# Post-norm transformer layer: rotary attention, then two groups of routed experts

A Trainium2 kernel in Tile, and a series of changes to it. Each change is traced through the code, then its result is given.

The kernel runs one layer over 8 sequences of 1024 tokens: projections from high and low fp32r splits, rotary rotation, attention, then two groups of 32 experts with two experts per token. For each batch, operand and half, `rotate` makes three bf16 parts, `store_parts` writes them to the DRAM tiles `qd` and `kd`, and `load_stack` reads them back four heads at a time into a ring of three `qs` and `ks` tiles. Batch 0 is prepared in a prologue, with the parts of half 0 in the four `w4` slots and those of half 1 in the six `ptp` slots, which open after the weight-loading pool `wload` has closed. Matmuls write PSUM, ScalarE and VectorE evacuate it, and `load` keeps the DMAs of `nc.sync` in program order. The framework assigns slots at first writes and adds the semaphores between tile accesses, while `InOrder.pinned` also keeps the prologue's compute instructions in program order.

## The inputs

The reference program's inputs, by name, type and shape:

~~~text
L0_attn_x: float32 [8, 1024, 256]
L0_attn_Wq: float32 [256, 256]
L0_attn_bq: float32 [256]
L0_attn_Wk: float32 [256, 256]
L0_attn_bk: float32 [256]
L0_attn_Wv: float32 [256, 256]
L0_attn_bv: float32 [256]
L0_attn_Wo: float32 [256, 256]
L0_attn_bo: float32 [256]
L0_ffn_router_w0: float32 [256, 32]
L0_ffn_wg0: float32 [32, 256, 128]
L0_ffn_wu0: float32 [32, 256, 128]
L0_ffn_wd0: float32 [32, 128, 256]
L0_ffn_router_w1: float32 [256, 32]
L0_ffn_wg1: float32 [32, 256, 128]
L0_ffn_wu1: float32 [32, 256, 128]
L0_ffn_wd1: float32 [32, 128, 256]
~~~

## The kernel

This version passes the check below. Parts that the changes do not touch are left out, as marked.

~~~python
from collections import defaultdict
from contextlib import ExitStack, nullcontext
import numpy as np
import concourse.bass as bass
import concourse.tile as tile
from concourse import mybir
from concourse.bass import ds, ts
from concourse.masks import make_identity
from concourse._compat import with_exitstack
F32 = mybir.dt.float32
F32R = mybir.dt.float32r
BF16 = mybir.dt.bfloat16
I32 = mybir.dt.int32
U32 = mybir.dt.uint32
AF = mybir.ActivationFunctionType
ALU = mybir.AluOpType
AX = mybir.AxisListType
P = 128
B, L, D = 8, 1024, 256
H, DH = 16, 16
E, HID, TOPK = 32, 128, 2
NG = H // 4
NTB = L // P
NT = B * NTB
NV = B * 2 * NG
CAP = B * L
BLK = 128
NBLK = B * L * TOPK // BLK + E
LEVELS = (2, 4, 6, 7, 8)
DONE = {b: (b * L * TOPK + E * (BLK - 1)) // BLK for b in LEVELS}
EARLY = ((B - 1) * L * TOPK - E * (BLK - 1)) // BLK
RUN = NBLK - E // 2
NOWHERE = 1 << 22
EPS = 1e-5
SPB = 2 * NG * NTB
NS = B * SPB
LEAD = 5
FIRST = 3
DMA = 4
MAX, TABLES, TAIL, MAKE, SCATTER, PARTS = range(6)
RATES = {"pe": (0.28, 0.7), "dve": (0.14, 0.8), "act": (0.2, 0.8), "pool": (1.25, 1.5)}
LAST_RATES = {**RATES, "dve": (0.28, 0.8)}
END_RATES = {"pe": (0.4, 0.7), "dve": (1.0, 1.0), "act": (0.3, 0.8), "pool": (1.25, 1.5)}
BLOCK_RATES = {"pe": (0.35, 0.7), "dve": (0.42, 0.8), "act": (0.4, 0.8), "pool": (0.31, 1.1)}
PINNED = True
KQ = 96
QPARTS = (0, 1, 2, 0, 1, 0)
KPARTS = (0, 0, 0, 1, 1, 2)
def bc(ap, axis, n):
    ap = ap.unsqueeze(axis)
    shape = list(ap.shape)
    shape[axis] = n
    return ap.to_broadcast(shape)
@with_exitstack
def postln_attn_moe_kernel(ctx: ExitStack, tc: tile.TileContext, x, xt, w, small, bo, wgu0, wd0, wgu1, wd1,
                           rope, out):
    nc = tc.nc
    PSUM = bass.MemoryType.PSUM
    const = ctx.enter_context(tc.tile_pool(name="const", bufs=1))
    dram = ctx.enter_context(tc.tile_pool(name="dram", bufs=1, space=bass.MemoryType.DRAM))
    xs = [dram.tile([E * CAP, D], F32, name=f"xs{g}") for g in range(2)]
    md = [dram.tile([E * CAP, 2], F32, name=f"md{g}") for g in range(2)]
    yk = [dram.tile([2 * B * L + NBLK * BLK, D], F32, name=f"yk{g}") for g in range(2)]
    yd = dram.tile([B * L, D], F32, name="yd")
    qd = [dram.tile([H, 2, 6, DH // 2, L], BF16, name=f"qd{i}") for i in range(2)]
    kd = [dram.tile([H, 2, 6, DH // 2, L], BF16, name=f"kd{i}") for i in range(2)]
    avd = [dram.tile([H, 32, L], F32, name=f"avd{i}") for i in range(2)]
    rzd = [dram.tile([P, 64], F32, name=f"rzd{i}") for i in range(2)]
    xv = x.rearrange("b l d -> (b l) d").rearrange("(t p) d -> p t d", p=P)
    ydv = yd.rearrange("(t p) d -> p t d", p=P)
    order = tc.keep_in_program_order
    def load(dst, src):
        return order(nc.sync.dma_start(dst, src))
    class InOrder:
        pinned = False
        def __init__(self, engine):
            self.engine, self.last = engine, {}
        def __getattr__(self, name):
            f = getattr(self.engine, name)
            def traced(*a, **k):
                i = f(*a, **k)
                self.last.pop("other", None)
                self.last["other"] = i.ins
                return order(i) if InOrder.pinned else i
            return traced
    pe, act, dve, gps = (InOrder(e) for e in (nc.tensor, nc.scalar, nc.vector, nc.gpsimd))
    def scatter_rows(kind, out, rows, src):
        last = [i for k, i in gps.last.items() if k != kind]
        with tc.issue_after(last[-1]) if last else nullcontext():
            ins = nc.gpsimd.indirect_dma_start(out=out[:, :], out_offset=bass.IndirectOffsetOnAxis(ap=rows, axis=0),
                                               in_=src, in_offset=None).ins
        gps.last.pop(kind, None)
        gps.last[kind] = ins
        return ins
    ident = const.tile([P, P], F32, name="ident")
    make_identity(nc, ident)
    epsc = const.tile([P, 1], F32, name="epsc")
    nc.vector.memset(epsc, EPS)
    iota_e = const.tile([P, E], F32, name="iota_e")
    nc.gpsimd.iota(iota_e, pattern=[[1, E]], base=0, channel_multiplier=0,
                   allow_small_or_imprecise_dtypes=True)
    iota_p = const.tile([P, 1], F32, name="iota_p")
    nc.gpsimd.iota(iota_p, pattern=[[1, 1]], base=0, channel_multiplier=1,
                   allow_small_or_imprecise_dtypes=True)
    count = const.tile([P, 2 * E], F32, name="count")
    nc.vector.memset(count, 0.0)
    make, attn, after, rest, final = (ExitStack() for _ in range(5))
    def pool(stack, name, bufs, side="left", **kw):
        return stack.enter_context(tc.tile_pool(name=name, bufs=bufs, side=side, **kw))
    t2, t4 = pool(rest, "t2", 3, "right"), pool(rest, "t4", 4, "right")
    t1, w4 = pool(after, "t1", 1, "right"), pool(after, "w4", 4, "right")
    a1, a2, a3 = (pool(attn, f"a{i}", i, "right") for i in (1, 2, 3))
    qs, ks, vt, free = [None] * 3, [None] * 3, [None] * 2, {}
    def ring(stack, i):
        r = pool(stack, f"ring{i}", 1, "right")
        qs[i] = r.tile([KQ + 3, 4, 512], BF16, name=f"qs{i}")
        ks[i] = r.tile([KQ + 3, 2, 4, 512], BF16, name=f"ks{i}")
    def values_of(stack, i):
        vt[i] = pool(stack, f"vt{i}", 1, "right").tile([P, NTB, H, DH + 1], F32, name=f"vt{i}")
    ring(attn, (NV - 1) % 3)
    values_of(attn, (B - 1) % 2)
    for step, what, i in ((NS - NTB, ring, (NV - 2) % 3), (NS - 2 * NTB, ring, (NV - 3) % 3),
                          (SPB * (B - 1), values_of, B % 2)):
        free[step] = ExitStack()
        what(free[step], i)
    wpool = pool(make, "wpool", 1)
    cs = wpool.tile([P, 2, L], F32, name="cs")
    wqT, wkT = ([wpool.tile([P, 2, 2, P], F32R, name=f"w{n}T{i}") for i in range(2)] for n in "qk")
    wvT = [wpool.tile([P, 2, D], F32R, name=f"wvT{i}") for i in range(2)]
    bqc = wpool.tile([P, 2], F32, name="bqc")
    bkc = wpool.tile([P, 2], F32, name="bkc")
    zero = wpool.tile([P, D], F32, name="zero")
    nowhere = wpool.tile([P, E, 2], F32, name="nowhere")
    identb = a1.tile([P, P], BF16, name="identb")
    nc.vector.tensor_copy(identb, ident)
    woT = [t1.tile([P, 2, D], F32R, name=f"woT{i}") for i in range(2)]
    wr = t1.tile([P, 2, 2 * E], F32, name="wr")
    bob = t1.tile([P, D], F32, name="bob")
    iota_k = t1.tile([P, 2], F32, name="iota_k")
    nc.gpsimd.iota(iota_k, pattern=[[1, 2]], base=0, channel_multiplier=0,
                   allow_small_or_imprecise_dtypes=True)
    onesb = t1.tile([P, P], BF16, name="onesb")
    nc.vector.memset(onesb, 1.0)
    before = t1.tile([P, P], BF16, name="before")
    nc.gpsimd.memset(before, 1.0)
    nc.gpsimd.affine_select(out=before, in_=before, compare_op=ALU.is_gt, fill=0.0, base=0,
                            pattern=[[1, P]], channel_multiplier=-1)
    iota_t = t1.tile([P, NT], F32, name="iota_t")
    nc.gpsimd.iota(iota_t, pattern=[[2 * P, NT]], base=0, channel_multiplier=2,
                   allow_small_or_imprecise_dtypes=True)
    p1 = pool(after, "p1", 3, space=PSUM)
    p2 = pool(attn, "p2", 2, space=PSUM)
    pa = pool(attn, "pa", 1, space=PSUM)
    w4k = pool(make, "w4k", 2)
    xp = pool(make, "xp", 2)
    rp = pool(make, "rp", 3)
    def ps2(name):
        return p2.tile([P, 2, 512], F32, tag="p2", name=name)
    def bank(name, dt=F32):
        return p1.tile([P, 512], dt, tag="p1", name=name)
    xin = {}
    def load_x(b, half):
        xin[b, half] = w4k.tile([P, 2, 512], F32, tag="xin", name=f"xin{b}_{half}")
        load(xin[b, half], xt[b, half])
    def split(hi, lo, src):
        act.copy(hi, src)
        dve.tensor_tensor(lo, src, hi, ALU.subtract)
    av = pa.tile([P, 512], F32, name="av")
    nc.vector.memset(av, 0.0)
    wload = ExitStack()
    wl = pool(wload, "wload", 1)
    wn = wl.tile([P, 4, 2, D], F32, name="wn")
    nc.scalar.dma_start(wn[:, 0:2], w[:, 0:2])
    for half in range(2):
        load_x(0, half)
    sm = wl.tile([P, 6], F32, name="sm")
    nc.scalar.dma_start(sm, small[:, 0:6])
    load(cs, rope)
    nc.scalar.dma_start(wn[:, 2:4], w[:, 2:4])
    bo1 = wl.tile([P, D], F32, name="bo1")
    load(bo1, bo.partition_broadcast(P))
    load(wr.rearrange("p c e -> p (c e)"), small[:, 6:])
    nc.vector.tensor_copy(bkc, sm[:, 0:2])
    nc.vector.tensor_copy(bqc, sm[:, 2:4])
    def split_weights(*which):
        for n in which:
            dst = (wkT, wqT, wvT, woT)[n]
            split(*(t if n >= 2 else t.rearrange("p c a m -> p c (a m)") for t in dst), wn[:, n])
    bvr = wl.tile([P, 2, P], F32, name="bvr")
    nc.vector.memset(bvr, 1.0)
    for c in range(2):
        nc.vector.tensor_scalar_mul(bvr[:, c, :], bvr[:, c, :], sm[:, 4 + c : 5 + c])
    def output_bias():
        ps = ps2("psbo")
        for c in range(2):
            pe.matmul(ps[:, 0, 0:D], bvr[:, c, :], wn[:, 3, c, :], start=(c == 0), stop=(c == 1))
        dve.tensor_tensor(bob, bo1, ps[:, 0, 0:D], ALU.add)
    for i in range(3):
        nc.gpsimd.memset(ks[i][KQ : KQ + 3], 1.0)
    for v in vt:
        nc.gpsimd.memset(v[:, :, :, DH:], 1.0)
    nc.gpsimd.memset(zero, 0.0)
    nc.gpsimd.memset(nowhere[:, :, 0], float(NOWHERE))
    nc.gpsimd.memset(nowhere[:, :, 1], 0.0)
    def zeros(g, q):
        def first(a):
            return a.rearrange("(e n) d -> n e d", e=E)[0:P]
        load(first(xs[g])[:, ts(q, 8), :], bc(zero, 1, 8))
        if q == 0:
            load(first(md[g]), nowhere)
    xT, raw, pt = {}, {}, {}
    def products(out, lhs, rhs, part):
        steps = [(i, j, c) for i, j in ((0, 0), (0, 1), (1, 0)) for c in range(2)]
        for n, (i, j, c) in enumerate(steps):
            if n % part == 0:
                yield int(n > 0), dict(pe=0.64)
            pe.matmul(out, lhs(i, c), rhs(j, c), start=n == 0, stop=n == len(steps) - 1)
    def split_x(b, half, eng):
        x = xin.pop((b, half))
        hi, lo = xT[b, half] = [xp.tile([P, 2, 512], F32R, tag=f"xT{i}", name=f"xT{b}_{half}_{i}") for i in range(2)]
        for c in range(2):
            yield 1, dict(act=0.5)
            act.copy(hi[:, c, :], x[:, c, :])
        for c in range(2):
            yield 1, dict(pool=1.2)
            eng.tensor_tensor(lo[:, c, :], x[:, c, :], hi[:, c, :], ALU.subtract)
    def project_qk(b, op, half):
        r = raw[b, op, half] = rp.tile([P, 2, 512], F32, tag="raw", name=f"raw{b}_{op}_{half}")
        x = xT[b, half]
        w, bias = ((wqT, bqc), (wkT, bkc))[op]
        for a in range(2):
            yield 1, dict(bank=1)
            ps = bank(f"psqk{b}_{op}_{half}_{a}")
            yield from products(ps, lambda i, c: w[i][:, c, a, :], lambda j, c: x[j][:, c, :], 3)
            yield 0, dict(act=0.57, bank=-1)
            act.activation(r[:, a, :], ps, AF.Identity, bias=bias[:, a : a + 1])
    def project_v(b, half):
        x = xT[b, half]
        for t in (0, 2):
            yield 1, dict(bank=1)
            ps = bank(f"psv{b}_{half}_{t}").rearrange("p (t d) -> p t d", t=2)
            for k in range(2):
                yield k, {}
                yield from products(ps[:, k, :], lambda i, c: x[i][:, c, ts(t + k, P)], lambda j, c: wvT[j][:, c, :], 6)
            yield 0, dict(act=0.48, bank=-1)
            act.copy(vt[b % 2][:, ds(half * 4 + t, 2), :, 0:DH], ps.rearrange("p t (h i) -> p t h i", h=H))
    def rotate(b, op, half, eng):
        r = raw.pop((b, op, half))
        t = w4k.tile([P, 2, 512], F32, tag="rt", name=f"rt{b}_{op}_{half}")
        if b or half:
            parts = [ptp.tile([P, 2, 512], BF16, tag="pt", name=f"pt{b}_{op}_{half}_{i}") for i in range(3)]
        else:
            both = [w4.tile([P, 2, 2, 512], BF16, tag="w4", name=f"pt{b}_{op}_{half}_{i}") for i in range(2)]
            parts = [both[0][:, 0], both[0][:, 1], both[1][:, 0]]
        h, m, l = pt[b, op, half] = parts
        cos, sin = (cs[:, i, ts(half, 512)] for i in range(2))
        for dst, by in ((t, sin), (r, cos)):
            for a in range(2):
                yield 0, dict(pool=1.22)
                eng.tensor_tensor(dst[:, a, :], r[:, a, :], by, ALU.mult)
        for a, sign in ((0, ALU.subtract), (1, ALU.add)):
            for dst in (h, r):
                yield 0, dict(pool=1.22)
                eng.tensor_tensor(dst[:, a, :], r[:, a, :], t[:, 1 - a, :], sign)
        for dst, a, b in ((m, r, h), (r, r, h), (l, r, m)):
            yield 0, dict(pool=2.1)
            eng.tensor_tensor(dst, a, b, ALU.subtract)
    def store_parts(b, op, half, heads=range(H), queue=nc.sync):
        src = pt[b, op, half]
        dst, parts = ((qd, QPARTS), (kd, KPARTS))[op]
        rows = ds(heads.start * 8, len(heads) * 8)
        for i in sorted(range(6), key=lambda i: parts[i]):
            order(queue.dma_start(dst[b % 2][heads.start : heads.stop, half, i],
                                  src[parts[i]][rows].rearrange("p a t -> p (a t)")))
    def unit(v):
        b, i = divmod(v, 2 * NG)
        return b, *divmod(i, NG)
    def load_stack(v, op):
        b, half, g = unit(v)
        src, dst = ((qd, qs[v % 3]), (kd, ks[v % 3]))[op]
        for i in range(2) if op else (half,):
            load(dst[0:KQ, i] if op else dst[0:KQ],
                 src[b % 2][ts(g, 4), i].rearrange("h b i (a t) -> (b i a) h t", a=2))
    negm = {}
    def max_tile(m):
        v, k = divmod(m, 2 * NTB)
        t, j = divmod(k, 4)
        if k == 0:
            negm[v] = a2.tile([P, 4, NTB // 2], F32, tag="negm", name=f"negm{v}")
        ps = ps2(f"psm{v}_{k}")
        for c in range(2):
            pe.matmul(ps[:, c, :], qs[v % 3][0:KQ, j, ts(t, P)],
                      ks[v % 3][0:KQ, c, j, :], start=True, stop=True)
        dve.tensor_reduce(negm[v][:, j, t : t + 1], ps.rearrange("p a n -> p (a n)"), AX.X,
                          ALU.max, negate=True)
    def finish_max(v):
        yield 0, {}
        n = negm.pop(v)
        p = a2.tile([P, 3, 4, NTB // 2], BF16, tag="negp", name=f"negp{v}")
        yield 0, dict(dve=0.1)
        dve.tensor_copy(p[:, 0], n)
        yield 1, dict(dve=0.2)
        dve.tensor_tensor(p[:, 1], n, p[:, 0], ALU.subtract)
        dve.tensor_tensor(n, n, p[:, 0], ALU.subtract)
        yield 1, dict(dve=0.1)
        dve.tensor_tensor(p[:, 2], n, p[:, 1], ALU.subtract)
        yield 2, dict(pe=0.06, bank=1)
        ps = bank(f"psn{v}", BF16)[0:48, 0:P]
        pe.transpose(ps, p.rearrange("p s j t -> p (s j t)"), identb)
        yield 0, dict(act=0.16, bank=-1)
        nm = a2.tile([48, P], BF16, tag="nm", name=f"nm{v}")
        act.copy(nm, ps)
        load(qs[v % 3][KQ : KQ + 3].rearrange("s j (t p) -> s (j t) p", p=P), nm)
    es = {}
    def score(v, c, j, wide):
        if j == 0:
            es[v, c] = a3.tile([P, 4, 512], F32, tag="es", name=f"es{v}_{c}")
        if wide and j % 2:
            return
        n = 2 if wide else 1
        name = f"pss{v}_{c}_{j}"
        ps = ps2(name) if wide else bank(name).rearrange("p (n q) -> p n q", n=1)
        for i in range(n):
            pe.matmul(ps[:, i, :], ks[v % 3][:, c // 4, j + i, ts(c % 4, P)], qs[v % 3][:, j + i, :], start=True, stop=True)
        act.activation(es[v, c][:, j : j + n, :], ps, AF.Exp, scale=DH ** -0.5)
    def values(v, c):
        b, half, g = unit(v)
        e = es.pop((v, c))
        for j in range(4):
            pe.matmul(av[ds(32 * j, DH + 1), :], vt[b % 2][:, c, 4 * g + j, :], e[:, j, :],
                      start=(c == 0), stop=(c == NTB - 1))
    def keep_values(v, c):
        b, half, g = unit(v)
        if c == NTB - 1:
            ev = a2.tile([P, 512], F32, tag="ev", name=f"ev{v}")
            act.copy(ev, av)
            left["act"] = min(left["act"] - 0.48, 0)
            load(avd[b % 2][ts(g, 4), :, ts(half, 512)], ev)
    def inverse_std(eng, v, r, t, nb, mv):
        mean, var = mv[:, :, 0], mv[:, :, 1]
# ... lines 341 to 345 left out
        yield 0, dict(dve=0.2)
        eng.tensor_scalar(r.bitcast(I32), t.bitcast(I32), -1.0, float(0x5F3759DF), op0=ALU.mult, op1=ALU.add)
        for i in range(3):
            yield 0, dict(dve=0.2)
# ... lines 350 to 352 left out
            yield 0, dict(dve=0.2)
            eng.scalar_tensor_tensor(r, t, 1.5, r, op0=ALU.add, op1=ALU.mult)
        yield 0, dict(dve=0.2)
        eng.scalar_tensor_tensor(nb, mean, -1.0, r, op0=ALU.mult, op1=ALU.mult)
    NH = NTB // 2
    S = 2 * NH
    def tail(b, half):
        nm = f"{b}_{half}"
        tiles = ds(b * NTB + half * NH, NH)
        def small(pool, shape, tag, dt=F32):
            return pool.tile(shape, dt, tag=tag, name=f"{tag}{nm}")
        side, on = (gps, "pool") if b < B - 1 else (dve, "dve")
        def cost(us):
            return {on: us * (2 if on == "pool" else 1)}
# ... lines 367 to 504 left out
        if last:
            flow(SCATTER, 2 * (NS + 1 + EARLY), scatter(b, rows, mt, spos, (1,)))
    def scatter(b, rows, mt, spos, groups):
        yield 1, {}
        for g in groups:
# ... lines 510 to 522 left out
    upto, same = (t1.tile([E2, E2], F32, name=n) for n in ("upto", "same"))
    grp = t1.tile([E2, 2, P], F32, name="grp")
    iota_b, ind, pos = (t1.tile([E2, NBLK], F32, name=n) for n in ("iota_b", "ind", "pos"))
    base_e, round_up = (t1.tile([E2, 1], F32, name=n) for n in ("base_e", "round_up"))
# ... lines 527 to 542 left out
    table, used = {}, []
    def numbers(nm, what, src, n, row, dst):
        yield 1, dict(pe=0.5, bank=1)
        ps = bank(f"pst{nm}{what}")[:, 0 : 2 * NBLK].rearrange("p (g n) -> p g n", g=2)
        for g in range(len(dst)):
            pe.matmul(ps[:, g, 0:n], grp[:, g, :], src[:, 0:n], start=True, stop=True)
        yield 0, dict(dve=0.5, bank=-1)
        for g, (d, i) in enumerate(dst):
            dve.tensor_scalar(d, ps[row, g, i:n], *{"e": (1.0 / CAP, 0.0), "r": (1.0, 0.0), "o": (1.0, float(BLK))}[what],
                              op0=ALU.mult, op1=ALU.add)
    def tables(level):
        last = level == len(LEVELS) - 1
        cols = t1.tile([E2, 8], F32, tag="cols", name=f"cols{level}")
        cnt, nb, ends, first, off, lim = (cols[:, i : i + 1] for i in range(6))
        nbi = t1.tile([E2, 1], I32, tag="nbi", name=f"nbi{level}")
        upto_now = t1.tile([E2, 1], F32, tag=f"used{level % 2}", name=f"used{level}")
        t, i, p = (t1.tile([E2, NBLK], F32, tag=f"r{i}", name=f"r{level}_{i}") for i in range(3))
# ... lines 560 to 580 left out
        dve.tensor_copy(ends, ps)
        dve.tensor_tensor(first, ends, nb if used else upto_now, ALU.subtract)
        if used:
            dve.tensor_tensor(off, first, used[-1], ALU.subtract)
        yield 0, dict(dve=0.6)
        dve.tensor_scalar(t, iota_b, ends, None, op0=ALU.is_ge)
        dve.tensor_scalar(p, iota_b, off if used else first, float(BLK), op0=ALU.subtract, op1=ALU.mult)
        yield 0, dict(dve=0.6)
        dve.scalar_tensor_tensor(i, iota_b, first, t, op0=ALU.is_ge, op1=ALU.subtract)
        dve.tensor_tensor(p, p, i, ALU.mult)
        if level:
            yield 0, dict(dve=0.6)
            dve.tensor_tensor(ind, ind, i, ALU.add)
            dve.tensor_tensor(pos, pos, p, ALU.add)
        used.append(upto_now)
        if level == len(LEVELS) - 2:
            yield 0, dict(dve=0.6)
            dve.tensor_scalar(i, ind, base_e, None, op0=ALU.mult)
            dve.tensor_tensor(t, i, pos, ALU.add)
            for what, src, row in (("e", i, 0), ("r", t, 32)):
                yield from numbers(level, what, src, EARLY, slice(row, row + 1), [(table["br"][row : row + 1, 0:EARLY], 0)])
        if last:
            yield 0, dict(dve=0.6)
            dve.tensor_scalar(lim, cnt, float(-BLK), 0.0, op0=ALU.add, op1=ALU.max)
            dve.tensor_scalar(t, pos, lim, None, op0=ALU.min)
            dve.tensor_tensor(pos, pos, t, ALU.subtract)
            yield 0, dict(dve=0.6)
            dve.scalar_tensor_tensor(pos, ind, float(-BLK), pos, op0=ALU.mult, op1=ALU.add)
            yield 0, dict(dve=0.6)
            dve.tensor_scalar(i, ind, base_e, None, op0=ALU.mult)
            dve.tensor_tensor(t, i, t, ALU.add)
            def places(tab, row):
                return [(tab[row, EARLY:NBLK], EARLY), (tab[row, NBLK : 2 * NBLK], 0)]
            for what, src, tab, row in (("e", i, table["br"], slice(0, 1)), ("r", t, table["br"], slice(32, 33)),
                                        ("o", pos, table["o"], slice(0, P))):
                yield from numbers(level, what, src, NBLK, row, places(tab, row))
            yield 0, dict(dve=0.2)
            dve.tensor_copy(table["run"], table["o"][0:1, RUN : 2 * NBLK : NBLK])
    todo = defaultdict(list)
    def at(step, task):
        todo[step].append(task)
    flows, now = [], [-1 << 20]
    left = defaultdict(float, bank=1)
    def flow(priority, slot, gen):
        f = [priority, slot, {}, gen]
        flows.append(f)
        flows.sort(key=lambda f: f[0])
        advance(f, max(slot, now[0]))
    def advance(f, slot):
        try:
            gap, f[2] = next(f[3])
            f[1] = slot + gap
        except StopIteration:
            flows[:] = [i for i in flows if i is not f]
    def run(slot, rates):
        now[0] = slot
        for e, (rate, most) in rates.items():
            left[e] = min(left[e] + rate, most)
        while True:
            for f in list(flows):
                need = f[2]
                if need.get("bank", 0) > 0 and f[0] > MAX and flows[0][0] == MAX:
                    continue
                if f[1] <= slot and all(left[e] > 0 for e, t in need.items() if t > 0 and (f[0] > MAX or e == "bank")):
                    for e, t in need.items():
                        left[e] -= t
                    for e in ("dve", "act"):
                        left[e] += need.get("pe", 0)
                    advance(f, slot)
                    break
            else:
                return
    def make_parts(b, op, half):
        yield from rotate(b, op, half, gps)
        yield DMA // 2, {}
        store_parts(b, op, half)
        if (b, op, half) == (B - 1, 0, 1):
            make.close()
    def make_qkv(b):
        for half in range(2):
            yield from split_x(b, half, gps)
            yield 2, {}
        for op, half in ((1, 0), (1, 1), (0, 0), (0, 1)):
            yield from project_qk(b, op, half)
            flow(PARTS, 0, make_parts(b, op, half))
            if op == 0:
                yield from project_v(b, half)
    for b in range(1, B):
        s0 = SPB * (b - 1) if b > 1 else -NTB - LEAD
        for half in range(2 if b > 1 else 0):
            at(s0 - 10 + half, lambda b=b, h=half: load_x(b, h))
        at(s0 - 6 * (b > 1), lambda b=b: flow(MAKE, -1 << 20, make_qkv(b)))
    for step, stack in free.items():
        at(step, stack.close)
    for v in range(2, NV):
        for op in (1, 0):
            at(NTB * (v - 2) + (FIRST if v % (2 * NG) == 0 else 0), lambda v=v, o=op: load_stack(v, o))
    for v in range(NV):
        at(NTB * v - LEAD - 1, lambda v=v: flow(MAX, 2 * (NTB * v - LEAD), finish_max(v)))
    for b in range(B):
        for half in range(2):
            step = SPB * b + NG * NTB * (half + 1) + 1
            at(step, lambda b=b, h=half, s=step: flow(TAIL, 2 * s, tail(b, h)))
    def through(gen):
        for _ in gen:
            pass
    InOrder.pinned = True
    split_weights(0, 1)
    for half in range(2):
        through(split_x(0, half, dve))
    for op, half in ((1, 0), (0, 0), (1, 1), (0, 1)):
        through(project_qk(0, op, half))
        through(rotate(0, op, half, gps if (op, half) == (0, 0) else dve))
        if (op, half) == (0, 0):
            split_weights(2, 3)
            output_bias()
            wload.close()
            ptp = pool(make, "ptp", 6)
    for half in range(2):
        load_x(1, half)
        through(project_v(0, half))
    InOrder.pinned = False
    store_parts(0, 1, 0, range(4))
    store_parts(0, 0, 0, range(4), nc.scalar)
    store_parts(0, 1, 1, range(4))
    for op in (1, 0):
        load_stack(0, op)
    for op, half in ((1, 0), (1, 1), (0, 0)):
        store_parts(0, op, half, range(4, H))
    for op in (1, 0):
        load_stack(1, op)
    store_parts(0, 0, 1)
    for i in range(8):
        g, q = divmod(i, 4)
        at(8 * i, lambda g=g, q=q: zeros(g, q))
    weights = ((wgu0, wd0), (wgu1, wd1))
    wts = [[None, None], [None, None]]
    def open_weights(stack, g, i, side):
        shape, n = (([P, E, 2, 2, HID], 2), ([P, E, D], 4))[i]
        t = wts[g][i] = pool(stack, f"we{g}_{i}", 1, side).tile(shape, F32, name=f"we{g}_{i}")
        if i == 0:
            t = t.rearrange("p e i j f -> p e (i j f)")
        return [lambda q=q: load(t[:, ts(q, n)], weights[g][i][:, ts(q, n)]) for q in range(E // n)]
    mp, ex = {}, [ExitStack() for _ in range(2)]
    st, expert, row0 = {}, {}, {}
    xload = []
    AHEAD = 4
    def registers(engine, row, g, n, top, into, after):
        with tc.issue_after(after) if after is not None else nullcontext():
            _, v = nc.values_load_multi_w_load_instructions(
                table["br"][row : row + 1, ds(g * NBLK + n, AHEAD)], engines=[engine], min_val=0, max_val=top,
                skip_runtime_bounds_check_because="the table holds no others")
        for i in range(AHEAD):
            into[g, n + i] = v[i]
    def fetch(g, n):
# ... lines 736 to 740 left out
        xb = mp[4].tile([P, D], F32, tag="xb", name=f"xb{g}_{n}")
        mb = mp[9].tile([P, 2], F32, tag="mb", name=f"mb{g}_{n}")
        for dst, src in ((xb, xs), (mb, md)):
            ld = load(dst, src[g][ds(r0, BLK), :])
            if g == 0 and n < EARLY:
                tc.declare_no_dep(ld.ins, group="late", reason="these blocks were full before")
# ... lines 747 to 749 left out
    def turn(g, n):
        xb, mb = st[g, n]
        ps = banks("px", f"px{g}_{n}")[:, 0 : 2 * BLK].rearrange("p (j n) -> p j n", j=2)
        for j in range(2):
            order(nc.tensor.transpose(ps[:, j, :], xb[:, j:D:2], ident))
        xbT = mp[2].tile([P, 2, BLK], F32, tag="xbT", name=f"xbT{g}_{n}")
        order(nc.vector.tensor_copy(xbT, ps))
        i = g * NBLK + n
        to = mp[9].tile([P, 1], I32, tag="to", name=f"to{g}_{n}")
        if g == 0 and n < EARLY:
            order(nc.vector.tensor_copy(to, mb[:, 0:1]))
        else:
            a = mp[2].tile([P, 1], F32, tag="a", name=f"a{g}_{n}")
            order(nc.vector.scalar_tensor_tensor(a, iota_p, table["o"][:, i : i + 1], table["far"],
                                                 op0=ALU.is_lt, op1=ALU.mult))
            order(nc.vector.tensor_tensor(a, a, mb[:, 0:1], ALU.add))
            order(nc.vector.scalar_tensor_tensor(to, iota_p, float(2 * B * L + n * BLK), a, op0=ALU.add, op1=ALU.min))
        st[g, n] = [xbT, mb, to]
    def up(g, n):
# ... lines 769 to 774 left out
        for j in range(2):
            mm = order(nc.tensor.matmul(pgu[:, 0 : 2 * HID], xbT[:, j, :],
                                        wgu[:, ds(e, 1), :, j, :].rearrange("p e i f -> p (e i) f"),
                                        start=(j == 0), stop=(j == 1)))
        if n % AHEAD == AHEAD - 1 and n + 1 not in (RUN, NBLK):
            registers(mybir.EngineType.PE, 0, g, n + 1, E - 1, expert, mm.ins)
        h = mp[2].tile([P, HID], F32, tag="h", name=f"h{g}_{n}")
        order(nc.scalar.activation(h, pgu[:, 0:HID], AF.Silu))
        order(nc.vector.tensor_tensor(h, h, pgu[:, HID : 2 * HID], ALU.mult))
        st[g, n].append(h)
    def turn_h(g, n):
        h = st[g, n][3]
        ps = banks("ph", f"ph{g}_{n}")[:, 0:BLK]
        order(nc.tensor.transpose(ps, h, ident))
        hT = mp[2].tile([P, BLK], F32, tag="hT", name=f"hT{g}_{n}")
        order(nc.scalar.copy(hT, ps))
        st[g, n].append(hT)
    def down(g, n):
        _, mb, to, _, hT = st.pop((g, n))
        e = expert.pop((g, n))
        pyt = banks("py", f"py{g}_{n}")[:, 0:D]
        order(nc.tensor.matmul(pyt, hT, wts[g][1][:, ds(e, 1), :].rearrange("p e f -> p (e f)"), start=True,
                               stop=True))
        yb = mp[3].tile([P, D], F32, tag="yb", name=f"yb{g}_{n}")
        order(nc.scalar.activation(yb, pyt, AF.Copy, scale=mb[:, 1:2]))
# ... lines 800 to 806 left out
    BEFORE = 16
    def behind_run(g):
        return nc.values_load(table["run"][:, g : g + 1], min_val=0, max_val=BLK,
                              skip_runtime_bounds_check_because="a number of a block's rows")
    def group(g, between):
        def blocks(start, stop, between=lambda n: None):
            for n in range(start, stop + 7):
                for lag, stage in ((0, fetch), (5, up), (3, turn), (6, turn_h), (7, down)):
                    if start <= n - lag < stop:
                        stage(g, n - lag)
                between(n)
        more = []
        def also(n):
            if n == RUN - BEFORE:
                more.append(behind_run(g))
            between(n)
# ... lines 823 to 830 left out
    def open_tables():
        kp = pool(ctx, "kp", 1)
        table["far"] = kp.tile([P, 1], F32, name="far")
        nc.gpsimd.memset(table["far"], float(NOWHERE))
        table["br"] = kp.tile([33, 2 * NBLK], I32, name="br")
        table["run"] = kp.tile([1, 2], I32, name="run")
        table["o"] = kp.tile([P, 2 * NBLK], BF16, name="tab")
    def open_experts():
        for n in (2, 3, 4, 9):
            mp[n] = pool(ctx, f"m{n}", n)
        for i, part in enumerate(open_weights(ex[0], 0, 0, "left")):
            at(NS - 2 * SPB // NG + 2 + i, part)
    def open_down():
        for i, part in enumerate(open_weights(ex[0], 0, 1, "left")):
            at(NS - NTB + 2 + i // 2, part)
# ... lines 846 to 849 left out
    def tasks(step):
        for task in todo.pop(step, []):
            task()
# ... lines 853 to 886 left out
    def banks(tag, name):
        if own:
            return own[tag].tile([P, 512], F32, tag=tag, name=name)
        return ring5.tile([P, 512], F32, tag="ring", name=name)
# ... lines 891 to 912 left out
    fp = ctx.enter_context(tc.tile_pool(name="fp", bufs=1))
    f3 = ctx.enter_context(tc.tile_pool(name="f3", bufs=6))
    f4 = ctx.enter_context(tc.tile_pool(name="f4", bufs=4))
    acc = fp.tile([P, NT, D], F32, name="acc")
    ov = out.rearrange("b l d -> (b l) d").rearrange("(t p) d -> p t d", p=P)
    CT = 2
    NF = NT // CT
    EVERY = 2.7
    LATE = NF // 2
    part = {}
    def rows_in(g, i, pool):
        if g == 0:
            load(acc[:, ts(i, CT), :], ydv[:, ts(i, CT), :])
        r = part[g, i] = pool.tile([P, CT, 2, D], F32, tag="r", name=f"r{g}_{i}")
        ld = load(r.rearrange("p t k d -> p t (k d)"),
                  yk[g][0 : 2 * B * L].rearrange("(t p k) d -> p t (k d)", p=P, k=2)[:, ts(i, CT), :])
        b = next(b for b in LEVELS if i * CT < b * NTB)
        if g and b < B:
            tc.declare_no_dep(ld.ins, group=f"behind{b}", reason="these tokens' rows are all of the blocks before")
            tc.add_to_no_dep_group(f"read{b}", ld.ins)
    def group_rows(i):
        return acc[:, ts(i, CT), :]
    def finish(i0, n):
        t0 = i0 * CT
        n *= CT
        mv = f4.tile([P, n, 2], F32, tag="mv", name=f"mvf{i0}")
        st = f4.tile([P, n, 6], F32, tag="bst", name=f"bstf{i0}")
# ... lines 940 to 945 left out
        v, r, t, nb = (f4.tile([P, n], F32, tag=f"is{k}", name=f"isf{i0}_{k}") for k in range(4))
# ... lines 947 to 952 left out
    def store(i):
        yield 0, {}
        load(ov[:, ts(i, CT), :], group_rows(i))
    S1 = now[0] + 16
    def pair(g, i, eng):
        r = part[g, i]
        paired.append((g, i))
        yield 0, dict(dve=0.6) if eng is dve else dict(pool=1.2)
        eng.tensor_tensor(r[:, :, 0, :], r[:, :, 0, :], r[:, :, 1, :], ALU.add)
    def add(g, i):
        yield 0, dict(dve=0.6)
        rows = group_rows(i)
        dve.tensor_tensor(rows, rows, part.pop((g, i))[:, :, 0, :], ALU.add)
        if g and i < LATE and i % 4 == 3:
            flow(TAIL, 0, finish(i - 3, 4))
# ... lines 968 to 974 left out
    def combine():
        for k, (n, g, i) in enumerate(seq):
            if (g, i) in behind:
                return
            yield max(0, S1 + n - now[0]), {}
            rows_in(g, i, f3)
            if k >= 2:
                yield from pair(*seq[k - 2][1:], gps)
            if k >= 3:
                yield from add(*seq[k - 3][1:])
    GROUP_RATES = {"dve": (0.75, 1.0), "act": (0.8, 1.0), "pool": (0.6, 1.3)}
    flow(MAKE, S1, combine())
    InOrder.pinned = True
    def between(n):
        run(S1 + n, GROUP_RATES)
    group(1, between)
    ex[1].close()
    fr = ctx.enter_context(tc.tile_pool(name="fr", bufs=NF - LATE))
# ... lines 993 to 995 left out
    def moments(i):
        rows = group_rows(i)
        mv = late[i] = fr.tile([P, CT, 2], F32, tag="mv", name=f"mvl{i}")
        st = fr.tile([P, CT, 6], F32, tag="bst", name=f"bstl{i}")
        for j in range(CT):
            dve.bn_stats(st[:, j, :], rows[:, j, :])
        for j in range(CT):
            dve.bn_aggr(mv[:, j, :], st[:, j, :])
        act.activation(mv[:, :, 1], mv[:, :, 1], AF.Sqrt, bias=epsc)
    def norm(i):
        rows, mv = group_rows(i), late.pop(i)
        nb = fr.tile([P, CT], F32, tag="nb", name=f"nbl{i}")
        dve.reciprocal(mv[:, :, 1], mv[:, :, 1])
        dve.scalar_tensor_tensor(nb, mv[:, :, 0], -1.0, mv[:, :, 1], op0=ALU.mult, op1=ALU.mult)
        for j in range(CT):
            act.activation(rows[:, j, :], rows[:, j, :], AF.Identity, bias=nb[:, j : j + 1], scale=mv[:, j, 1:2])
# ... lines 1012 to 1024 left out
def rope_table():
    inv = np.float32(1.0) / np.float32(10000.0) ** (np.arange(0, DH, 2, dtype=np.float32) / np.float32(DH))
    freqs = np.outer(inv, np.arange(L, dtype=np.float32))
    rows = np.stack([np.cos(freqs), np.sin(freqs)], axis=1).astype(np.float32)
    return np.ascontiguousarray(np.tile(rows, (H, 1, 1)))
def kernel_arrays(inputs):
    def a(name):
        return np.asarray(inputs["L0_" + name])
    def columns(v):
        return v.reshape(H, 2, DH // 2).transpose(0, 2, 1).reshape(P, 2)
# ... lines 1035 to 1053 left out
def kernel(**inputs):
    import concourse.bacc as _bacc
    from concourse.bass_utils import run_bass_kernel_spmd as _run
    nc = _bacc.Bacc("TRN2", target_bir_lowering=False, num_devices=1)
    arrays = kernel_arrays(inputs)
    args = [nc.dram_tensor(name, a.shape, mybir.dt.from_np(a.dtype), kind="ExternalInput").ap()
            for name, a in arrays.items()]
    args.append(nc.dram_tensor("out_0_dram", (B, L, D), F32, kind="ExternalOutput").ap())
    with tile.TileContext(nc) as tc:
        postln_attn_moe_kernel(tc, *args)
    r = _run(nc, [arrays], core_ids=[0])
    return r.results[0]["out_0_dram"]
~~~

## The check

Each version is built for the chip and then run in the instruction-level simulator with its race detector on. The run must end, and the outputs must be finite and agree with the reference within bounds. A version can fail by a data race (a PSUM bank conflict among them), a semaphore race, a deadlock, NaN or inf, wrong values, a read of memory that it has not written, or a refusal by the build. The simulator fills memory that was never written with NaN and refuses most reads of bytes that still belong to an earlier tile. Tile gives a tile its slot at its first write; tiles of one tag take their slots in the order in which the code first writes them, while other ready work may be reordered; a deadlock over slots is found when the kernel is built.

## Change 1, to the kernel above

~~~diff
--- before.py
+++ after.py
@@ -163,8 +163,8 @@
         xin[b, half] = w4k.tile([P, 2, 512], F32, tag="xin", name=f"xin{b}_{half}")
         load(xin[b, half], xt[b, half])
     def split(hi, lo, src):
-        act.copy(hi, src)
-        dve.tensor_tensor(lo, src, hi, ALU.subtract)
+        nc.scalar.copy(hi, src)
+        nc.vector.tensor_tensor(lo, src, hi, ALU.subtract)
     av = pa.tile([P, 512], F32, name="av")
     nc.vector.memset(av, 0.0)
     wload = ExitStack()
@@ -186,15 +186,17 @@
         for n in which:
             dst = (wkT, wqT, wvT, woT)[n]
             split(*(t if n >= 2 else t.rearrange("p c a m -> p c (a m)") for t in dst), wn[:, n])
-    bvr = wl.tile([P, 2, P], F32, name="bvr")
-    nc.vector.memset(bvr, 1.0)
-    for c in range(2):
-        nc.vector.tensor_scalar_mul(bvr[:, c, :], bvr[:, c, :], sm[:, 4 + c : 5 + c])
     def output_bias():
+        bvc = sm[:, 4:6]
+        wof = wn[:, 3]
+        bvr = wl.tile([P, 2, P], F32, name="bvr")
+        nc.vector.memset(bvr, 1.0)
+        for c in range(2):
+            nc.vector.tensor_scalar_mul(bvr[:, c, :], bvr[:, c, :], bvc[:, c : c + 1])
         ps = ps2("psbo")
         for c in range(2):
-            pe.matmul(ps[:, 0, 0:D], bvr[:, c, :], wn[:, 3, c, :], start=(c == 0), stop=(c == 1))
-        dve.tensor_tensor(bob, bo1, ps[:, 0, 0:D], ALU.add)
+            nc.tensor.matmul(ps[:, 0, 0:D], bvr[:, c, :], wof[:, c, :], start=(c == 0), stop=(c == 1))
+        nc.vector.tensor_tensor(bob, bo1, ps[:, 0, 0:D], ALU.add)
     for i in range(3):
         nc.gpsimd.memset(ks[i][KQ : KQ + 3], 1.0)
     for v in vt:
@@ -247,7 +249,7 @@
     def rotate(b, op, half, eng):
         r = raw.pop((b, op, half))
         t = w4k.tile([P, 2, 512], F32, tag="rt", name=f"rt{b}_{op}_{half}")
-        if b or half:
+        if b:
             parts = [ptp.tile([P, 2, 512], BF16, tag="pt", name=f"pt{b}_{op}_{half}_{i}") for i in range(3)]
         else:
             both = [w4.tile([P, 2, 2, 512], BF16, tag="w4", name=f"pt{b}_{op}_{half}_{i}") for i in range(2)]
@@ -265,13 +267,12 @@
         for dst, a, b in ((m, r, h), (r, r, h), (l, r, m)):
             yield 0, dict(pool=2.1)
             eng.tensor_tensor(dst, a, b, ALU.subtract)
-    def store_parts(b, op, half, heads=range(H), queue=nc.sync):
+    def store_parts(b, op, half, heads=range(H)):
         src = pt[b, op, half]
         dst, parts = ((qd, QPARTS), (kd, KPARTS))[op]
         rows = ds(heads.start * 8, len(heads) * 8)
         for i in sorted(range(6), key=lambda i: parts[i]):
-            order(queue.dma_start(dst[b % 2][heads.start : heads.stop, half, i],
-                                  src[parts[i]][rows].rearrange("p a t -> p (a t)")))
+            load(dst[b % 2][heads.start : heads.stop, half, i], src[parts[i]][rows].rearrange("p a t -> p (a t)"))
     def unit(v):
         b, i = divmod(v, 2 * NG)
         return b, *divmod(i, NG)
@@ -684,13 +685,12 @@
     def through(gen):
         for _ in gen:
             pass
-    InOrder.pinned = True
     split_weights(0, 1)
     for half in range(2):
-        through(split_x(0, half, dve))
+        through(split_x(0, half, nc.vector))
     for op, half in ((1, 0), (0, 0), (1, 1), (0, 1)):
         through(project_qk(0, op, half))
-        through(rotate(0, op, half, gps if (op, half) == (0, 0) else dve))
+        through(rotate(0, op, half, nc.gpsimd if (op, half) == (0, 0) else nc.vector))
         if (op, half) == (0, 0):
             split_weights(2, 3)
             output_bias()
@@ -699,13 +699,11 @@
     for half in range(2):
         load_x(1, half)
         through(project_v(0, half))
-    InOrder.pinned = False
-    store_parts(0, 1, 0, range(4))
-    store_parts(0, 0, 0, range(4), nc.scalar)
-    store_parts(0, 1, 1, range(4))
+    for op, half, n in ((1, 0, 4), (1, 1, 4), (1, 0, H), (0, 0, 4)):
+        store_parts(0, op, half, range(4) if n == 4 else range(4, H))
     for op in (1, 0):
         load_stack(0, op)
-    for op, half in ((1, 0), (1, 1), (0, 0)):
+    for op, half in ((1, 1), (0, 0)):
         store_parts(0, op, half, range(4, H))
     for op in (1, 0):
         load_stack(1, op)
~~~

The change lets the prologue's instructions run unpinned, puts every batch-0 rotation's parts in `w4` tiles, builds `bvr` inside `output_bias` and issues all `store_parts` DMAs from `nc.sync` in a new order. Two things are to be checked: whether `ptp` takes over `wload`'s bytes only after their last readers, and whether each `w4` slot's release depends on no `nc.sync` store queued behind one that needs it.

`wload` holds `wn` (8192 bytes per partition), `bo1` and `bvr` (1024 each) and the small `sm`. The `split_weights` calls and `output_bias()` read them, all traced before `wload.close()`, and `ptp = pool(make, "ptp", 6)` opens afterwards. A tile's release depends on every access to it, so this place holds.

Under `if b:` each batch-0 rotation takes two `w4` tiles, and `w4` has 4 slots. Rotations `(1, 0)` and `(0, 0)` fill them. The fifth tile, `pt0_1_1_0`, is first written as `h` in the loop `for dst in (h, r):` of rotation `(1, 1)`, and needs a release.

`load` keeps this order on `nc.sync`: key half 0 heads 0–3, key half 1 heads 0–3, key half 0 heads 4–15, query half 0 heads 0–3, and later heads 4–15. The second store reads `pt0_1_1_0`, so it waits for that write. The key half 0 tiles are held until the third store and the query tiles until later ones, all queued behind the second. The write waits for a slot, the slot for a store, and that store for the write.

Verdict: it deadlocks.

Result: the version deadlocked.

~~~text
DeadlockException: Deadlock detected!
Tile pt0_1_1_0_341 (needed by I-347, InstTensorTensor from kernel.py::266) is waiting for a slot of tag 'w4' of pool 'w4' (bufs=4); all of that tag's slots are held by pt0_0_0_0_294, pt0_0_0_1_295, pt0_1_0_0_263, pt0_1_0_1_264.
If the tiles on a line above must be live at the same time, raise bufs= for their tag or give some of them another tag.
  line 1060, in kernel: with tile.TileContext(nc) as tc:
~~~

## Change 2, to the kernel above

~~~diff
--- before.py
+++ after.py
@@ -163,8 +163,8 @@
         xin[b, half] = w4k.tile([P, 2, 512], F32, tag="xin", name=f"xin{b}_{half}")
         load(xin[b, half], xt[b, half])
     def split(hi, lo, src):
-        act.copy(hi, src)
-        dve.tensor_tensor(lo, src, hi, ALU.subtract)
+        nc.scalar.copy(hi, src)
+        nc.vector.tensor_tensor(lo, src, hi, ALU.subtract)
     av = pa.tile([P, 512], F32, name="av")
     nc.vector.memset(av, 0.0)
     wload = ExitStack()
@@ -186,15 +186,17 @@
         for n in which:
             dst = (wkT, wqT, wvT, woT)[n]
             split(*(t if n >= 2 else t.rearrange("p c a m -> p c (a m)") for t in dst), wn[:, n])
-    bvr = wl.tile([P, 2, P], F32, name="bvr")
-    nc.vector.memset(bvr, 1.0)
-    for c in range(2):
-        nc.vector.tensor_scalar_mul(bvr[:, c, :], bvr[:, c, :], sm[:, 4 + c : 5 + c])
     def output_bias():
+        bvc = sm[:, 4:6]
+        wof = wn[:, 3]
+        bvr = wl.tile([P, 2, P], F32, name="bvr")
+        nc.vector.memset(bvr, 1.0)
+        for c in range(2):
+            nc.vector.tensor_scalar_mul(bvr[:, c, :], bvr[:, c, :], bvc[:, c : c + 1])
         ps = ps2("psbo")
         for c in range(2):
-            pe.matmul(ps[:, 0, 0:D], bvr[:, c, :], wn[:, 3, c, :], start=(c == 0), stop=(c == 1))
-        dve.tensor_tensor(bob, bo1, ps[:, 0, 0:D], ALU.add)
+            nc.tensor.matmul(ps[:, 0, 0:D], bvr[:, c, :], wof[:, c, :], start=(c == 0), stop=(c == 1))
+        nc.vector.tensor_tensor(bob, bo1, ps[:, 0, 0:D], ALU.add)
     for i in range(3):
         nc.gpsimd.memset(ks[i][KQ : KQ + 3], 1.0)
     for v in vt:
@@ -265,13 +267,12 @@
         for dst, a, b in ((m, r, h), (r, r, h), (l, r, m)):
             yield 0, dict(pool=2.1)
             eng.tensor_tensor(dst, a, b, ALU.subtract)
-    def store_parts(b, op, half, heads=range(H), queue=nc.sync):
+    def store_parts(b, op, half, heads=range(H)):
         src = pt[b, op, half]
         dst, parts = ((qd, QPARTS), (kd, KPARTS))[op]
         rows = ds(heads.start * 8, len(heads) * 8)
         for i in sorted(range(6), key=lambda i: parts[i]):
-            order(queue.dma_start(dst[b % 2][heads.start : heads.stop, half, i],
-                                  src[parts[i]][rows].rearrange("p a t -> p (a t)")))
+            load(dst[b % 2][heads.start : heads.stop, half, i], src[parts[i]][rows].rearrange("p a t -> p (a t)"))
     def unit(v):
         b, i = divmod(v, 2 * NG)
         return b, *divmod(i, NG)
@@ -684,13 +685,12 @@
     def through(gen):
         for _ in gen:
             pass
-    InOrder.pinned = True
     split_weights(0, 1)
     for half in range(2):
-        through(split_x(0, half, dve))
+        through(split_x(0, half, nc.vector))
     for op, half in ((1, 0), (0, 0), (1, 1), (0, 1)):
         through(project_qk(0, op, half))
-        through(rotate(0, op, half, gps if (op, half) == (0, 0) else dve))
+        through(rotate(0, op, half, nc.gpsimd if (op, half) == (0, 0) else nc.vector))
         if (op, half) == (0, 0):
             split_weights(2, 3)
             output_bias()
@@ -699,13 +699,11 @@
     for half in range(2):
         load_x(1, half)
         through(project_v(0, half))
-    InOrder.pinned = False
-    store_parts(0, 1, 0, range(4))
-    store_parts(0, 0, 0, range(4), nc.scalar)
-    store_parts(0, 1, 1, range(4))
+    for op, half, n in ((1, 0, 4), (1, 1, 4), (1, 0, H), (0, 0, 4)):
+        store_parts(0, op, half, range(4) if n == 4 else range(4, H))
     for op in (1, 0):
         load_stack(0, op)
-    for op, half in ((1, 0), (1, 1), (0, 0)):
+    for op, half in ((1, 1), (0, 0)):
         store_parts(0, op, half, range(4, H))
     for op in (1, 0):
         load_stack(1, op)
~~~

The change lets the prologue's instructions run unpinned, builds `bvr` inside `output_bias`, and issues every `store_parts` DMA from `nc.sync` in a new order. Two things are to be checked: whether the batch-0 `ptp` tiles are written only after the last reads of `wn`, `sm`, `bvr` and `bo1` in `wload`, and whether each `load_stack` follows the stores of all the `qd` and `kd` heads it reads.

`wn`, `sm`, `bvr` and `bo1` are read by the copies into `bkc` and `bqc`, by both `split_weights` calls and by `output_bias()`. All are traced before `wload.close()`, and `ptp` opens after it. A `wload` tile's release depends on every access to it, on whichever engine, so unpinned writes into `ptp` still follow these reads. Rotations `(1, 0)` and `(0, 0)` use 2 `w4` tiles each for 4 slots; `(1, 1)` and `(0, 1)` use 3 `pt` tiles each for 6. No batch-0 part waits for a store.

`load_stack(0, op)` reads heads 0–3 of `kd` in both halves and of `qd` in half 0; entries `(1, 0, 4)`, `(1, 1, 4)` and `(0, 0, 4)` store them first. `load_stack(1, op)` reads heads 4–7, stored before it by `(1, 0, H)` and the loop over `((1, 1), (0, 0))`. Batch 0's other units are loaded by `at` tasks, which run after the whole prologue, `store_parts(0, 0, 1)` included. The Trainium skill's page "DMA: Bandwidth & Descriptors" says a shared queue does not order a read after a write. `qd` and `kd` are DRAM tiles, so each read waits for the completion of the stores it overlaps.

Verdict: it passes the check.

Result: the version passed the check.

## Change 3, to the kernel above

~~~diff
--- before.py
+++ after.py
@@ -270,8 +270,7 @@
         dst, parts = ((qd, QPARTS), (kd, KPARTS))[op]
         rows = ds(heads.start * 8, len(heads) * 8)
         for i in sorted(range(6), key=lambda i: parts[i]):
-            order(queue.dma_start(dst[b % 2][heads.start : heads.stop, half, i],
-                                  src[parts[i]][rows].rearrange("p a t -> p (a t)")))
+            load(dst[b % 2][heads.start : heads.stop, half, i], src[parts[i]][rows].rearrange("p a t -> p (a t)"))
     def unit(v):
         b, i = divmod(v, 2 * NG)
         return b, *divmod(i, NG)
~~~

The change makes `store_parts` issue every DMA through `load` on `nc.sync`, so the first query heads' store no longer uses `nc.scalar`. Two things are to be checked: whether the `(0, 0, 0)` store, now between the two key stores, waits on nothing that is queued behind it on `nc.sync`, and whether `load_stack(0, 0)` reads `qd` only after that store has landed.

Rotation `(0, 0)` runs on `gps` and writes the third and fourth `w4` tiles of 4 slots, so it waits for no release there. Its `raw` tile is the second of 3 slots, its `rt` tile the second of 2. Its inputs come from `xin`, `cs`, `sm` and `wn`, all loaded by DMAs issued before any store. The parts of `(1, 1)`, whose store now stands behind it on `nc.sync`, lie in `ptp` and feed nothing in this rotation. The store therefore waits only for work that needs no later DMA of its queue, and no circle forms.

`load_stack(0, 0)` reads `qd[0]`, heads 0–3, half 0, all six planes. The six DMAs of `store_parts(0, 0, 0, range(4), nc.scalar)` write exactly these from partitions 0–31; the last argument no longer matters. The Trainium skill's page "DMA: Bandwidth & Descriptors" states that one queue does not order a read after a write; only the full completion semaphore does. `qd` is a `dram.tile`, so its access history makes the read wait for those completions on either queue.

Verdict: it passes the check.

Result: the version passed the check.

## Change 4, on top of change 2

~~~diff
--- before.py
+++ after.py
@@ -249,7 +249,7 @@
     def rotate(b, op, half, eng):
         r = raw.pop((b, op, half))
         t = w4k.tile([P, 2, 512], F32, tag="rt", name=f"rt{b}_{op}_{half}")
-        if b or half:
+        if b:
             parts = [ptp.tile([P, 2, 512], BF16, tag="pt", name=f"pt{b}_{op}_{half}_{i}") for i in range(3)]
         else:
             both = [w4.tile([P, 2, 2, 512], BF16, tag="w4", name=f"pt{b}_{op}_{half}_{i}") for i in range(2)]
@@ -690,12 +690,12 @@
         through(split_x(0, half, nc.vector))
     for op, half in ((1, 0), (0, 0), (1, 1), (0, 1)):
         through(project_qk(0, op, half))
-        through(rotate(0, op, half, nc.gpsimd if (op, half) == (0, 0) else nc.vector))
         if (op, half) == (0, 0):
             split_weights(2, 3)
-            output_bias()
-            wload.close()
-            ptp = pool(make, "ptp", 6)
+        through(rotate(0, op, half, nc.gpsimd if (op, half) == (0, 0) else nc.vector))
+    output_bias()
+    wload.close()
+    ptp = pool(make, "ptp", 6)
     for half in range(2):
         load_x(1, half)
         through(project_v(0, half))
~~~

The change puts all batch-0 rotation parts in `w4` tiles, splits the remaining weights before the first query rotation, and moves `output_bias`, `wload.close` and the opening of `ptp` after the loop. Two things are to be checked: whether eight `w4` tiles fit four slots under the `nc.sync` order of `store_parts`, and whether `ptp` reuses `wload`'s bytes only after `output_bias` has read them.

Every batch-0 rotation now allocates `both`, two `w4` tiles, so four rotations need eight tiles from 4 slots. The loop order `((1, 0), (0, 0), (1, 1), (0, 1))` gives all four slots to the half-0 keys and queries. The next first write is that of `pt0_1_1_0`, through `h` in `for dst in (h, r):`, and it needs one of these four released.

The half-0 key tiles are read by entries `(1, 0, 4)` and `(1, 0, H)` of the store loop. Between the two stands `(1, 1, 4)`, which reads `pt0_1_1_0`, and `load` holds `nc.sync` to that order. So `(1, 1, 4)` waits for the write, `(1, 0, H)` waits behind `(1, 1, 4)`, the key tiles stay held until `(1, 0, H)`, and the write waits for a slot. The query tiles are read by stores queued later still. All 4 slots stay taken and the circle is closed.

`output_bias()` is traced before `wload.close()`, and `ptp` opens after both. A `wload` tile's release depends on all its readers, so that place is sound and does not break the circle.

Verdict: it deadlocks.

Result: the version deadlocked.

~~~text
DeadlockException: Deadlock detected!
Tile pt0_1_1_0_329 (needed by I-335, InstTensorTensor from kernel.py::266) is waiting for a slot of tag 'w4' of pool 'w4' (bufs=4); all of that tag's slots are held by pt0_0_0_0_298, pt0_0_0_1_299, pt0_1_0_0_263, pt0_1_0_1_264.
If the tiles on a line above must be live at the same time, raise bufs= for their tag or give some of them another tag.
  line 1060, in kernel: with tile.TileContext(nc) as tc:
~~~
